# Local attention: the first head group's output matmuls move to the next trip, with one joint output copy and a Vector-engine evacuation of its turned probabilities

A Trainium2 kernel in raw Bass, reviewed for correctness before it was run.

## The reference

~~~python
import numpy as np
import jax
import jax.numpy as jnp
def _softmax(x, axis=-1):
    return jax.nn.softmax(x, axis=axis)
def _gelu(x):
    return jax.nn.gelu(x, approximate=True)
def _silu(x):
    return jax.nn.silu(x)
def _sigmoid(x):
    return jax.nn.sigmoid(x)
def _layernorm(x, axis=-1, eps=1e-05):
    m = jnp.mean(x, axis=axis, keepdims=True)
    v = jnp.var(x, axis=axis, keepdims=True)
    return (x - m) / jnp.sqrt(v + eps)
def _scatter_add(tgt, idx, src, axis=0):
    return tgt.at[idx].add(src)
def _segment_sum(src, seg, n):
    return jax.ops.segment_sum(src, seg, n)
kernel_name = 'mk_adaln_d1_jaxref_r8_f835c7'
def setup_inputs(seed: int=0):
    np.random.seed(seed)
    _w = jnp.asarray
    def _L0_attn_setup():
        import jax, jax.numpy as jnp
        import numpy as np
        HEADS, HEAD_SIZE, FREQS, MAX_PERIOD = (16, 64, 32, 1250)
        D_MODEL = 128
        NEG_INF = -1000000000.0
        def sinusoid_embedding(seq_len, frequencies, max_period):
            pos = np.arange(seq_len, dtype=np.float64)[:, None]
            idx = np.arange(frequencies)[None, :]
            inv_freq = max_period ** (-(idx // 2 * 2) / frequencies)
            angle = pos * inv_freq
            table = np.where(idx % 2 == 0, np.sin(angle), np.cos(angle))
            return table.astype(np.float32)
        def relative_causal(scores):
            L = scores.shape[-1]
            d = jnp.clip(jnp.arange(L)[:, None] - jnp.arange(L)[None, :], 0, L - 1)
            return jnp.take_along_axis(scores, d[None, None, :, :], axis=-1)
        key = jax.random.key(seed)
        ks = jax.random.split(key, 4)
        u = np.sqrt(3.0)
        inp = jax.random.normal(ks[0], (2, 256, D_MODEL), dtype=jnp.float32)
        qkv = jax.random.uniform(ks[1], (D_MODEL, 3, HEADS, HEAD_SIZE), jnp.float32, -u, u)
        q_bias = jnp.zeros((HEADS, HEAD_SIZE), jnp.float32)
        positional = jax.random.uniform(ks[2], (FREQS, HEADS, HEAD_SIZE), jnp.float32, -u, u)
        out_kernel = jax.random.uniform(ks[3], (HEADS * HEAD_SIZE, D_MODEL), jnp.float32, -u, u)
        out_bias = jnp.zeros((D_MODEL,), jnp.float32)
        return {'input': inp, 'qkv': qkv, 'q_bias': q_bias, 'positional': positional, 'out_kernel': out_kernel, 'out_bias': out_bias}
    _L0_attn_in = _L0_attn_setup()
    def _L0_ffn_setup():
        import jax, jax.numpy as jnp
        import numpy as np
        DIM = 128
        DEPTH = 2
        HEADS = 8
        DIM_HEAD = 64
        WINDOW = 64
        INNER = HEADS * DIM_HEAD
        HID = int(DIM * 4 * 2 / 3)
        B, N = (2, 1024)
        QK_SCALE = 8.0
        def shift_token(t):
            t1, t2 = jnp.split(t, 2, axis=-1)
            t2 = jnp.pad(t2, ((0, 0), (1, 0), (0, 0)))[:, :-1]
            return jnp.concatenate([t1, t2], axis=-1)
        def l2norm(t):
            return t / jnp.clip(jnp.linalg.norm(t, axis=-1, keepdims=True), 1e-12)
        def rotate_half(x):
            x1, x2 = jnp.split(x, 2, axis=-1)
            return jnp.concatenate([-x2, x1], axis=-1)
        def rotary_xpos(q, k):
            n = q.shape[-2]
            half_idx = jnp.arange(0, DIM_HEAD, 2, dtype=jnp.float32)
            inv_freq = 1.0 / 10000.0 ** (half_idx / DIM_HEAD)
            t = jnp.arange(n, dtype=jnp.float32)
            freqs = t[:, None] * inv_freq[None, :]
            freqs = jnp.concatenate([freqs, freqs], axis=-1)
            base = (half_idx + 0.4 * DIM_HEAD) / (1.4 * DIM_HEAD)
            power = (t - n // 2) / float(WINDOW // 2)
            scale = base[None, :] ** power[:, None]
            scale = jnp.concatenate([scale, scale], axis=-1)
            cos, sin = (jnp.cos(freqs), jnp.sin(freqs))
            q = q * cos * scale + rotate_half(q) * sin * scale
            k = k * cos / scale + rotate_half(k) * sin / scale
            return (q, k)
        def local_attention(q, k, v):
            b, h, n, d = q.shape
            w = n // WINDOW
            bq = q.reshape(b, h, w, WINDOW, d) * QK_SCALE
            bk = k.reshape(b, h, w, WINDOW, d)
            bv = v.reshape(b, h, w, WINDOW, d)
            def look_around(t):
                p = jnp.pad(t, ((0, 0), (0, 0), (1, 0), (0, 0), (0, 0)))
                return jnp.concatenate([p[:, :, :w], p[:, :, 1:]], axis=3)
            bk, bv = (look_around(bk), look_around(bv))
            bt = jnp.arange(n).reshape(w, WINDOW)
            btp = jnp.pad(bt, ((1, 0), (0, 0)), constant_values=-1)
            btk = jnp.concatenate([btp[:w], btp[1:]], axis=1)
            sim = jnp.einsum('bhwid,bhwjd->bhwij', bq, bk)
            i = bt[:, :, None]
            j = btk[:, None, :]
            mask = (i < j) | (i > j + WINDOW) | (j == -1)
            sim = jnp.where(mask, -jnp.finfo(sim.dtype).max, sim)
            attn = jax.nn.softmax(sim, axis=-1)
            out = jnp.einsum('bhwij,bhwjd->bhwid', attn, bv)
            return out.reshape(b, h, n, d)
        def _layer(x, wqkv, qs, ksc, wo, lg, lb, w1, b1, w2, b2):
            b, n, _ = x.shape
            h = shift_token(x)
            qkv = h @ wqkv
            q, k, v = jnp.split(qkv, 3, axis=-1)
            to_heads = lambda t: t.reshape(b, n, HEADS, DIM_HEAD).transpose(0, 2, 1, 3)
            q, k, v = (to_heads(q), to_heads(k), to_heads(v))
            q = l2norm(q) * qs
            k = l2norm(k) * ksc
            q, k = rotary_xpos(q, k)
            o = local_attention(q, k, v)
            o = o.transpose(0, 2, 1, 3).reshape(b, n, INNER)
            x = x + o @ wo
            h = shift_token(x)
            mu = h.mean(-1, keepdims=True)
            var = h.var(-1, keepdims=True)
            h = (h - mu) / jnp.sqrt(var + 1e-05) * lg + lb
            h = h @ w1 + b1
            a, g = jnp.split(h, 2, axis=-1)
            h = a * jax.nn.gelu(g, approximate=False)
            x = x + h @ w2 + b2
            return x
        key = jax.random.key(seed)
        ks = jax.random.split(key, 6)
        return {'x': jax.random.normal(ks[0], (B, N, DIM), jnp.float32), 'wqkv': jax.random.normal(ks[1], (DEPTH, DIM, 3 * INNER), jnp.float32) * 0.02, 'q_scale': jnp.ones((DEPTH, DIM_HEAD), jnp.float32), 'k_scale': jnp.ones((DEPTH, DIM_HEAD), jnp.float32), 'wo': jax.random.normal(ks[2], (DEPTH, INNER, DIM), jnp.float32) * 0.02, 'ln_g': jnp.ones((DEPTH, DIM), jnp.float32), 'ln_b': jnp.zeros((DEPTH, DIM), jnp.float32), 'w1': jax.random.normal(ks[3], (DEPTH, DIM, 2 * HID), jnp.float32) * 0.02, 'b1': jnp.zeros((DEPTH, 2 * HID), jnp.float32), 'w2': jax.random.normal(ks[4], (DEPTH, HID, DIM), jnp.float32) * 0.02, 'b2': jnp.zeros((DEPTH, DIM), jnp.float32)}
    _L0_ffn_in = _L0_ffn_setup()
    _L0_c = _w((lambda *s: np.random.randn(*s).astype(np.float32) * 0.05)(4, 128))
    _L0_wmod = _w((lambda *s: np.random.randn(*s).astype(np.float32) * 0.05)(128, 6 * 128) * 128 ** (-0.5))
    _d = {'L0_attn_input': _L0_attn_in['input'], 'L0_attn_qkv': _L0_attn_in['qkv'], 'L0_attn_q_bias': _L0_attn_in['q_bias'], 'L0_attn_positional': _L0_attn_in['positional'], 'L0_attn_out_kernel': _L0_attn_in['out_kernel'], 'L0_attn_out_bias': _L0_attn_in['out_bias'], 'L0_ffn_wqkv': _L0_ffn_in['wqkv'], 'L0_ffn_q_scale': _L0_ffn_in['q_scale'], 'L0_ffn_k_scale': _L0_ffn_in['k_scale'], 'L0_ffn_wo': _L0_ffn_in['wo'], 'L0_ffn_ln_g': _L0_ffn_in['ln_g'], 'L0_ffn_ln_b': _L0_ffn_in['ln_b'], 'L0_ffn_w1': _L0_ffn_in['w1'], 'L0_ffn_b1': _L0_ffn_in['b1'], 'L0_ffn_w2': _L0_ffn_in['w2'], 'L0_ffn_b2': _L0_ffn_in['b2'], 'L0_c': _L0_c, 'L0_wmod': _L0_wmod}
    _x0 = _d['L0_attn_input']
    _d['L0_attn_input'] = jax.random.normal(jax.random.fold_in(jax.random.key(seed), 1), (4, 1024, 128), dtype=_x0.dtype)
    del _x0
    return _d
def reference(L0_attn_input, L0_attn_qkv, L0_attn_q_bias, L0_attn_positional, L0_attn_out_kernel, L0_attn_out_bias, L0_ffn_wqkv, L0_ffn_q_scale, L0_ffn_k_scale, L0_ffn_wo, L0_ffn_ln_g, L0_ffn_ln_b, L0_ffn_w1, L0_ffn_b1, L0_ffn_w2, L0_ffn_b2, L0_c, L0_wmod):
    def _L0_attn_ref(input, qkv, q_bias, positional, out_kernel, out_bias):
        import jax, jax.numpy as jnp
        import numpy as np
        HEADS, HEAD_SIZE, FREQS, MAX_PERIOD = (16, 64, 32, 1250)
        D_MODEL = 128
        NEG_INF = -1000000000.0
        def sinusoid_embedding(seq_len, frequencies, max_period):
            pos = np.arange(seq_len, dtype=np.float64)[:, None]
            idx = np.arange(frequencies)[None, :]
            inv_freq = max_period ** (-(idx // 2 * 2) / frequencies)
            angle = pos * inv_freq
            table = np.where(idx % 2 == 0, np.sin(angle), np.cos(angle))
            return table.astype(np.float32)
        def relative_causal(scores):
            L = scores.shape[-1]
            d = jnp.clip(jnp.arange(L)[:, None] - jnp.arange(L)[None, :], 0, L - 1)
            return jnp.take_along_axis(scores, d[None, None, :, :], axis=-1)
        b, s, x = input.shape
        n, h = (HEADS, HEAD_SIZE)
        w = qkv * (3.0 * x * h * n) ** (-0.25)
        q, k, v = jnp.einsum('bsx,xAnh->Abnsh', input, w)
        q = q + q_bias[:, None, :]
        a = jnp.einsum('bnqh,bnkh->bnqk', q, k) * h ** (-0.5)
        sins = jnp.asarray(np.sqrt(2.0) * sinusoid_embedding(s, FREQS, MAX_PERIOD))
        emb = jnp.einsum('sf,fnh->nsh', sins, positional * FREQS ** (-0.5))
        pos_scores = jnp.einsum('bnqh,nvh->bnqv', q, emb) * h ** (-0.5)
        a = a + relative_causal(pos_scores)
        mask = jnp.tril(jnp.ones((s, s), dtype=bool))
        a = jax.nn.softmax(jnp.where(mask, a, NEG_INF), axis=-1)
        o = jnp.einsum('bnqk,bnkh->bqnh', a, v).reshape(b, s, n * h)
        fan_in, fan_out = out_kernel.shape
        out = o @ (out_kernel * (fan_in * fan_out) ** (-0.25)) + out_bias
        return out
    def _L0_ffn_ref(x, wqkv, q_scale, k_scale, wo, ln_g, ln_b, w1, b1, w2, b2):
        import jax, jax.numpy as jnp
        import numpy as np
        DIM = 128
        DEPTH = 2
        HEADS = 8
        DIM_HEAD = 64
        WINDOW = 64
        INNER = HEADS * DIM_HEAD
        HID = int(DIM * 4 * 2 / 3)
        B, N = (2, 1024)
        QK_SCALE = 8.0
        def shift_token(t):
            t1, t2 = jnp.split(t, 2, axis=-1)
            t2 = jnp.pad(t2, ((0, 0), (1, 0), (0, 0)))[:, :-1]
            return jnp.concatenate([t1, t2], axis=-1)
        def l2norm(t):
            return t / jnp.clip(jnp.linalg.norm(t, axis=-1, keepdims=True), 1e-12)
        def rotate_half(x):
            x1, x2 = jnp.split(x, 2, axis=-1)
            return jnp.concatenate([-x2, x1], axis=-1)
        def rotary_xpos(q, k):
            n = q.shape[-2]
            half_idx = jnp.arange(0, DIM_HEAD, 2, dtype=jnp.float32)
            inv_freq = 1.0 / 10000.0 ** (half_idx / DIM_HEAD)
            t = jnp.arange(n, dtype=jnp.float32)
            freqs = t[:, None] * inv_freq[None, :]
            freqs = jnp.concatenate([freqs, freqs], axis=-1)
            base = (half_idx + 0.4 * DIM_HEAD) / (1.4 * DIM_HEAD)
            power = (t - n // 2) / float(WINDOW // 2)
            scale = base[None, :] ** power[:, None]
            scale = jnp.concatenate([scale, scale], axis=-1)
            cos, sin = (jnp.cos(freqs), jnp.sin(freqs))
            q = q * cos * scale + rotate_half(q) * sin * scale
            k = k * cos / scale + rotate_half(k) * sin / scale
            return (q, k)
        def local_attention(q, k, v):
            b, h, n, d = q.shape
            w = n // WINDOW
            bq = q.reshape(b, h, w, WINDOW, d) * QK_SCALE
            bk = k.reshape(b, h, w, WINDOW, d)
            bv = v.reshape(b, h, w, WINDOW, d)
            def look_around(t):
                p = jnp.pad(t, ((0, 0), (0, 0), (1, 0), (0, 0), (0, 0)))
                return jnp.concatenate([p[:, :, :w], p[:, :, 1:]], axis=3)
            bk, bv = (look_around(bk), look_around(bv))
            bt = jnp.arange(n).reshape(w, WINDOW)
            btp = jnp.pad(bt, ((1, 0), (0, 0)), constant_values=-1)
            btk = jnp.concatenate([btp[:w], btp[1:]], axis=1)
            sim = jnp.einsum('bhwid,bhwjd->bhwij', bq, bk)
            i = bt[:, :, None]
            j = btk[:, None, :]
            mask = (i < j) | (i > j + WINDOW) | (j == -1)
            sim = jnp.where(mask, -jnp.finfo(sim.dtype).max, sim)
            attn = jax.nn.softmax(sim, axis=-1)
            out = jnp.einsum('bhwij,bhwjd->bhwid', attn, bv)
            return out.reshape(b, h, n, d)
        def _layer(x, wqkv, qs, ksc, wo, lg, lb, w1, b1, w2, b2):
            b, n, _ = x.shape
            h = shift_token(x)
            qkv = h @ wqkv
            q, k, v = jnp.split(qkv, 3, axis=-1)
            to_heads = lambda t: t.reshape(b, n, HEADS, DIM_HEAD).transpose(0, 2, 1, 3)
            q, k, v = (to_heads(q), to_heads(k), to_heads(v))
            q = l2norm(q) * qs
            k = l2norm(k) * ksc
            q, k = rotary_xpos(q, k)
            o = local_attention(q, k, v)
            o = o.transpose(0, 2, 1, 3).reshape(b, n, INNER)
            x = x + o @ wo
            h = shift_token(x)
            mu = h.mean(-1, keepdims=True)
            var = h.var(-1, keepdims=True)
            h = (h - mu) / jnp.sqrt(var + 1e-05) * lg + lb
            h = h @ w1 + b1
            a, g = jnp.split(h, 2, axis=-1)
            h = a * jax.nn.gelu(g, approximate=False)
            x = x + h @ w2 + b2
            return x
        for l in range(DEPTH):
            x = _layer(x, wqkv[l], q_scale[l], k_scale[l], wo[l], ln_g[l], ln_b[l], w1[l], b1[l], w2[l], b2[l])
        return x
    x = L0_attn_input
    mod = (_silu(L0_c) @ L0_wmod).reshape(L0_c.shape[0], 6, 1, -1)
    sa, ca, ga, sb, cb, gb = (mod[:, 0], mod[:, 1], mod[:, 2], mod[:, 3], mod[:, 4], mod[:, 5])
    ga = (2 * (ga >= 0) - 1) * jnp.maximum(jnp.abs(ga), 0.25)
    gb = (2 * (gb >= 0) - 1) * jnp.maximum(jnp.abs(gb), 0.25)
    h = _layernorm(x, axis=-1) * (1 + ca) + sa
    x = x + ga * _L0_attn_ref(h, L0_attn_qkv, L0_attn_q_bias, L0_attn_positional, L0_attn_out_kernel, L0_attn_out_bias)
    h = _layernorm(x, axis=-1) * (1 + cb) + sb
    x = x + gb * _L0_ffn_ref(h, L0_ffn_wqkv, L0_ffn_q_scale, L0_ffn_k_scale, L0_ffn_wo, L0_ffn_ln_g, L0_ffn_ln_b, L0_ffn_w1, L0_ffn_b1, L0_ffn_w2, L0_ffn_b2)
    return x
_drawn_inputs = setup_inputs
def setup_inputs(seed=0):
    import zlib
    import numpy as np
    out = dict(_drawn_inputs(seed))
    spreads = {'L0_attn_q_bias': (0.0, 0.8),
     'L0_attn_out_bias': (0.0, 0.342),
     'L0_ffn_q_scale': (1.0, 0.6),
     'L0_ffn_k_scale': (1.0, 0.6),
     'L0_ffn_ln_g': (1.0, 0.6),
     'L0_ffn_ln_b': (0.0, 0.8),
     'L0_ffn_b1': (0.0, 0.8),
     'L0_ffn_b2': (0.0, 0.8)}
    factors = {'L0_attn_qkv': 3.264,
     'L0_attn_positional': 8.0,
     'L0_attn_out_kernel': 3.253,
     'L0_ffn_wqkv': 8.0,
     'L0_ffn_wo': 7.963,
     'L0_ffn_w1': 8.0,
     'L0_ffn_w2': 8.0}
    for name, (base, spread) in spreads.items():
        noise = np.random.default_rng([zlib.crc32(name.encode()), seed]).standard_normal(out[name].shape)
        drawn = base * np.exp(spread * noise) if base else spread * noise
        out[name] = jnp.asarray(drawn.astype(out[name].dtype))
    for name, factor in factors.items():
        out[name] = (out[name] * factor).astype(out[name].dtype)
    return out
~~~

## The kernel before

This version passed the check below.

Parts that the change does not touch are left out, as marked.

~~~python
import numpy as np
import concourse.bass as bass
from concourse import mybir
from contextlib import ExitStack, contextmanager
F32 = mybir.dt.float32
F32R = mybir.dt.float32r
BF16 = mybir.dt.bfloat16
ALU = mybir.AluOpType
ACT = mybir.ActivationFunctionType
AX = mybir.AxisListType
P = 128
B, S, D = 4, 1024, 128
H, DH, FREQS = 16, 64, 32
PAIRS = H // 2
TILES = S // P
CH = 512
DEPTH = 2
LH, LD = 8, 64
WIN = 64
HID = int(D * 4 * 2 / 3)
NHID = -(-HID // P)
BIG = -1e30
QKV_C = (3.0 * D * DH * H) ** -0.25
OUT_C = (H * DH * D) ** -0.25
ZW = S + 4
STEPS = [(c, j) for c in range(S // CH) for j in range(4 * (c + 1))]
PIECES = [(i, 0, min(P * (i + 1), CH)) for i in range(TILES)] + [(i, CH, P * (i + 1) - CH) for i in range(4, TILES)]
NS, NPC = len(STEPS), len(PIECES)
# ... lines 29 to 31 left out
def semaphores(nc, suffix=""):
    held = []
    def sem(name):
        held.append(nc.alloc_semaphore(name=name + suffix))
# ... lines 36 to 41 left out
def add_mod_and_weights(nc, m, i, scratch):
    with ExitStack() as ctx:
        sb = lambda n, s, d=F32: ctx.enter_context(nc.sbuf_tensor(n, s, d))
        ps = lambda n, s: ctx.enter_context(nc.psum_tensor(n, s, F32))
# ... lines 46 to 65 left out
        NC = 8
# ... lines 67 to 148 left out
def add_layernorm(nc, m, name, src, scale, shift, dst):
    N = B * S // CH
    with ExitStack() as ctx:
        sb = lambda n, s, d=F32: ctx.enter_context(nc.sbuf_tensor(f"{name}_{n}", s, d))
        ps = lambda n, s: ctx.enter_context(nc.psum_tensor(f"{name}_{n}", s, F32))
# ... lines 154 to 204 left out
        def _(act):
# ... lines 206 to 212 left out
            if dst == "split":
                for n in range(N):
                    act.wait_ge(mod_ready, n + 1)
                    act.activation(m.HH[:, n, :], dev[:, n, :], ACT.Copy).then_inc(hi_ready, 1)
        @block.gpsimd
        def _(pool):
# ... lines 219 to 222 left out
def add_attention(nc, m, i, scratch, dinv):
    ITERS = PAIRS // 2 * B
    PREP, SLOT = 10, 4
    with ExitStack() as ctx:
        sb = lambda n, s, d=F32: ctx.enter_context(nc.sbuf_tensor(n, s, d))
        ps = lambda n, s=(P, CH): ctx.enter_context(nc.psum_tensor(n, list(s), F32))
# ... lines 229 to 276 left out
        PROJ = [("q", 0, 0), ("q", 0, 1), ("k", 0, 0), ("k", 0, 1), ("q", 1, 0), ("q", 1, 1),
                ("v", 0, 0), ("v", 0, 1), ("vt", 0, 0), ("vt", 0, 1)]
        PROJ_AT = [(0, 1), (0, 3), (0, 7), (0, 9), (0, 11), (1, 1), (1, 3), (1, 5), (1, 7), (1, 10)]
        QH_AT = [(0, 3), (0, 5), (1, 3), (1, 5)]
        BY_POOL = [0, 4, 8]
        BY_DVE = [s for s in range(NS) if s not in BY_POOL]
        MAX_AT = [1, 1, 2, 2, 3, 3, 4, 5, 6, 6, 7, 7]
        MROW_AT, RCP_AT, OUT_AT = 8, 4, (4, 6)
        def pieces_at(s):
            return [p for p in range(NPC) if MAX_AT[p] == s]
        SUM_AT, NORM_AT = (2, 5), 9
# ... lines 288 to 344 left out
        def _(pe):
# ... lines 346 to 384 left out
            def scores(s, slot, t):
# ... lines 386 to 395 left out
                mm.then_inc(st_ready, 1)
            def outputs(s, n, q, e, k, g):
                c, j = STEPS[s]
                if j == 0:
# ... lines 400 to 427 left out
            with pe.Fori(0, ITERS) as it:
                for q in range(2):
                    g = 2 * it + q
                    for e in range(2):
                        n = 2 * g + e
                        nxt = (2 * q + e + 1) % SLOT
                        for s in range(NS):
# ... lines 435 to 462 left out
                            if s > 0:
                                outputs(s - 1, n, q, e, 2 * n + STEPS[s - 1][0], g)
                            else:
                                outputs(NS - 1, n - 1, q if e else 1 - q, 1 - e, None, None)
                            for p in []:
                                max_piece(p, nxt, n + 1)
            pe.wait_ge(pt_ready, 2 * NS * PAIRS * B + 1)
            outputs(NS - 1, 2 * PAIRS * B - 1, 1, 1, None, None)
            pe.wait_ge(wo_in[1], 16 * ITERS + 16)
            for c in range(2):
# ... lines 473 to 477 left out
        def _(act):
            def project(n, p, before):
# ... lines 480 to 482 left out
                if what == "k":
                    for h in range(2):
                        act.activation(kh[2 * p + h][0:DH, x], g0[DH * h:DH * h + DH, :], ACT.Copy, scale=QKV_C)\
                           .then_inc(kh_ready, 1)
                elif what == "v":
                    act.activation(vt[:, x], g0[:, :], ACT.Copy, scale=QKV_C).then_inc(g0_by_act, 1)
                elif what == "vt":
                    act.activation(vh[p][:, 4 * c:4 * c + 4, 0:3:2, :],
                                   g0[:, :].rearrange("p (t h d) -> p t h d", t=4, h=2), ACT.Copy).then_inc(vh_ready, 1)
            def q_high(r, p, before):
                x = slice(CH * (r % 2), CH * (r % 2) + CH)
                act.wait_ge(qsum_ready, 4 * before + r + 1)
                act.activation(qh[2 * p + r // 2][0:96, x], qf[0:96, r % 2, :], ACT.Copy).then_inc(qh_ready, 1)
            def exp(s, n):
                c, j = STEPS[s]
# ... lines 498 to 504 left out
            def chunk_out(n, e, c):
                act.wait_ge(pv_done, NS * n + (4 if c == 0 else NS) + 3)
                act.wait_ge(ot_ready, n + 2)
                act.activation(ou[e][:, CH * c:CH * c + CH], po[c][:, :], ACT.Copy).then_inc(ou_ready, 1)
            act.wait_ge(ready, 3)
            for n in range(PREP):
# ... lines 511 to 534 left out
        def _(dve):
# ... lines 536 to 586 left out
            T = slice(DH, DH + FREQS)
# ... lines 588 to 641 left out
        def _(pool):
# ... lines 643 to 651 left out
            def position_sum(r, projected, before):
                T = slice(DH, DH + FREQS)
# ... lines 654 to 669 left out
            pool.memset(ot[:, :], 0.0)
            pool.sem_inc(pt_ready, 1)
            pool.sem_inc(pv_done, 2)
            pool.sem_inc(pl_by_dve, 3)
            pool.sem_inc(ou_ready, 1)
            pool.sem_inc(ot_ready, 2)
            pool.sem_inc(den_in, 16)
            pool.sem_inc(rb_in, 16)
            pool.memset(rb[:, :], 0.0).then_inc(ready, 1)
            pool.wait_ge(ready, 3)
# ... lines 680 to 688 left out
                        r = 2 * e
                        before = (ot_ready, n + 2)
                        for s in range(NS):
                            if s in BY_POOL:
                                low_part(s, n, before)
                                before = low_parts(n, s)
                            if s in SUM_AT:
                                k = SUM_AT.index(s)
                                position_sum(r + k, g + 1, before)
                                q_low(r + k, 1 - q, g + 1)
                                before = (ql_ready, 4 * (g + 1) + r + k + 1)
                            if s == NORM_AT:
                                if e == 1:
                                    pool.wait_ge(g1_ready, 4 * g + 4)
                                normalise(n - 1, 1 - e, before)
                                before = (ot_ready, n + 3)
            last = 2 * PAIRS * B - 1
            normalise(last, 1, (ot_ready, last + 2))
def add_local_attention(nc, m, i, layer):
    NT, X = B * TILES, 4
    NIT = NT // X
    KW = 192
    GH = 4
    with ExitStack() as ctx:
        sb = lambda n, s, d=F32: ctx.enter_context(nc.sbuf_tensor(f"{n}_l{layer}", s, d))
        ps = lambda n, s=(P, CH): ctx.enter_context(nc.psum_tensor(f"{n}_l{layer}", list(s), F32))
        sem = ctx.enter_context(semaphores(nc, f"_l{layer}"))
        w32 = sb("w32", [P, 3 * CH])
        wh = sb("wh", [P, 3 * CH], F32R)
        wl = sb("wl", [P, 3 * CH], F32R)
        wo = sb("lwo", [P, LH // 2, P])
        tab = sb("tab", [P, TILES, 2, 2, LD])
        scl = sb("scl", [P, 2, 2, LD])
        zt = sb("zt", [P, 2, 2, P], F32R)
        qk = sb("qk", [P, 2, 2, CH])
        t1 = sb("t1", [P, 2, CH])
        t2 = sb("t2", [P, 2, CH])
        sq = sb("sq", [P, 2, CH])
        ss = sb("ss", [P, 2 * LH])
        nhalf = sb("nhalf", [P, 2 * LH])
        r = sb("r", [P, X, 2 * LH])
        qT = sb("qT", [P, LH // 2, P])
        kT = sb("kT", [P, 2, LH // 2, KW])
        v = sb("v", [P, 4, CH])
        pb = sb("pb", [P, 2, GH, 2 * P])
        mx = sb("mx", [P, 2, GH])
        nm = sb("nm", [P, 2, GH])
        sums = sb("sums", [P, 2, GH])
        rs = sb("rs", [P, 2, GH])
        pT = sb("pT", [P, 2, CH])
        oT = sb("oT", [P, LH // 2, P])
        qk_ps = ps("qk_ps", (P, 2, CH))
        s_ps = ps("s_ps", (P, 2, CH))
        v_ps, ta_ps, tb_ps, o_ps = ps("v_ps"), ps("ta_ps"), ps("tb_ps"), ps("o_ps")
        loaded, tabs, w_split, ready = sem("loaded"), sem("tabs"), sem("w_split"), sem("lready")
        zt_hi, zt_ready = sem("zt_hi"), sem("zt_ready")
        qk_ready, qk_copied, sq_ready, summed, ss_ready, r_ready = (
            sem("qk_ready"), sem("qk_copied"), sem("sq_ready"), sem("summed"), sem("ss_ready"), sem("r_ready"))
        cos_done, sin_done, turned, rot_ready = sem("cos_done"), sem("sin_done"), sem("turned"), sem("rot_ready")
        v_ready, v_read = sem("v_ready"), sem("v_read")
        ta_ready, ta_read, tb_ready, tb_read, kT_ready, halo = (
            sem("ta_ready"), sem("ta_read"), sem("tb_ready"), sem("tb_read"), sem("kT_ready"), sem("halo"))
        s_ready, mx_done, nm_ready, exp_done, rs_ready, pn_ready = (
            sem("s_ready"), sem("lmx_done"), sem("nm_ready"), sem("exp_done"), sem("rs_ready"), sem("pn_ready"))
        o_ready, oT_ready, wo_ready, z_done = sem("o_ready"), sem("oT_ready"), sem("wo_ready"), sem("z_done")
        block = ctx.enter_context(nc.Block())
        def zoff(it, x):
            k = x // X
            turn = (it + (NIT + k)) & (NIT - 1) if k else it
            return (turn >> 1) * ZW + (turn & 1) * (X * P) + P * (x % X)
        def tile_in_batch(it, x):
            k = x // X
            turn = (it + (NIT + k)) & (NIT - 1) if k else it
            return (turn & 1) * X + x % X
        def table(a, T, d):
            w = d.stop - d.start
            if isinstance(T, int):
                src = tab[:, T:T + 1, a, :, d]
            else:
                src = tab[:, bass.ds(T, 1), a, :, d]
            return src.rearrange("p o b d -> p (o b) d").unsqueeze(2).broadcast_to([P, 2, LH, w])
        @block.sync
        def _(sp):
            sp.dma_start(w32[:, :], i["wqkv"][layer]).then_inc(loaded, 16)
            sp.dma_start(wo[:, :, :], i["lwo"][layer].rearrange("(q p) d -> p q d", p=P)).then_inc(loaded, 16)
            sp.dma_start(tab[:, :, :, :, :], i["rot"]).then_inc(loaded, 16)
            sp.dma_start(scl[:, :, :, :].rearrange("p a b d -> p (a b d)"),
                         i["qkscale"][layer:layer + 1].broadcast_to([P, 4 * LD])).then_inc(loaded, 16)
        @block.tensor
        def _(pe):
            def project(slot_ring):
                zh, zl = zt[:, slot_ring, 0, :], zt[:, slot_ring, 1, :]
                for n in range(3):
                    if n == 2:
                        yield
                    w = slice(CH * n, CH * n + CH)
                    out = qk_ps[:, n, :] if n < 2 else v_ps[:, :]
                    pe.matmul(out, zh, wh[:, w], start=True, stop=False)
                    pe.matmul(out, zh, wl[:, w], start=False, stop=False)
                    mm = pe.matmul(out, zl, wh[:, w], start=False, stop=True)
                    if n:
                        mm.then_inc(qk_ready if n == 1 else v_ready, 1)
                yield
            def scores(g, ring, mask):
                for e in range(2):
                    pe.matmul(s_ps[:, e, 0:2 * KW], m.identb[:, :], mask, start=True, stop=True)
                    for s in range(2):
                        rows = slice(LD * e, LD * e + LD)
                        mm = pe.matmul(s_ps[:, e, KW * s:KW * s + KW], qT[rows, 2 * g + s, :], kT[rows, ring, 2 * g + s, :],
                                       start=False, stop=True, skip_group_check=True)
                mm.then_inc(s_ready, 1)
            def turn_probs(g, s):
                bank, sm_ = (ta_ps, ta_ready) if s == 0 else (tb_ps, tb_ready)
                for e in range(2):
                    for a in range(2):
                        mm = pe.transpose(bank[:, P * (2 * e + a):P * (2 * e + a) + P],
                                          pb[:, g, 2 * s + e, P * a:P * a + P], m.ident[:, :])
                mm.then_inc(sm_, 1)
            def outputs(g, s, cur, prev):
                for e in range(2):
                    h = GH * g + 2 * s + e
                    d = slice(LD * h, LD * h + LD)
                    out = o_ps[LD * e:LD * e + LD, P * (2 * g + s):P * (2 * g + s) + P]
                    pe.matmul(out, v[:, prev, d], pT[:, s, 2 * P * e:2 * P * e + P], start=True, stop=False)
                    mm = pe.matmul(out, v[:, cur, d], pT[:, s, 2 * P * e + P:2 * P * e + 2 * P], start=False, stop=True)
                return mm
            def turn_qk():
                for n, (bank, sm_) in enumerate(((ta_ps, ta_ready), (tb_ps, tb_ready))):
                    for q in range(4):
                        mm = pe.transpose(bank[:, P * q:P * q + P], t1[:, n, P * q:P * q + P], m.ident[:, :])
                    mm.then_inc(sm_, 1)
            def finish_probs(t):
                pe.wait_ge(pn_ready, 2 * t + 1)
                pe.wait_ge(ta_read, 3 * t + 1)
                turn_probs(1, 0)
                pe.wait_ge(tb_read, 2 * t + 1)
                turn_probs(1, 1)
            def finish_outputs(t, cur, prev):
                pe.wait_ge(oT_ready, 2 * t + 1)
                pe.wait_ge(ta_read, 3 * t + 2)
                outputs(1, 0, cur, prev)
                pe.wait_ge(tb_read, 2 * t + 2)
                outputs(1, 1, cur, prev).then_inc(o_ready, 1)
            def product(t, last=False):
                pe.wait_ge(oT_ready, 2 * t + 2)
                if last:
                    pe.wait_ge(z_done, t + 1)
                else:
                    pe.wait_ge(v_read, t + 3)
                for q in range(4):
                    mm = pe.matmul(v_ps[:, 0:P], wo[:, q, :], oT[:, q, :], start=(q == 0), stop=(q == 3))
                mm.then_inc(wo_ready, 1)
            pe.wait_ge(w_split, 2)
            pe.wait_ge(ready, 2)
            for k in range(2):
                pe.wait_ge(zt_ready, k + 1)
                if k == 1:
                    pe.wait_ge(qk_copied, 1)
                    pe.wait_ge(v_read, 1)
                for _ in project(k):
                    pass
            pe.wait_ge(rot_ready, 1)
            turn_qk()
            with pe.Fori(0, NIT) as it:
                for x in range(X):
                    t = it * X + x
                    mask = m.lmask[:, bass.ds(it & 1, 1), :].rearrange("p a w -> p (a w)") if x == 0 else m.lmask[:, 1, :]
                    pe.wait_ge(ta_read, 3 * t + 1)
                    pe.wait_ge(kT_ready, t + 1)
                    pe.wait_ge(halo, t + 1)
                    pe.wait_ge(exp_done, 2 * t + 1)
                    scores(0, x % 2, mask)
                    finish_probs(t)
                    nxt = project(x % 2)
                    pe.wait_ge(zt_ready, t + 3)
                    pe.wait_ge(qk_copied, t + 2)
                    next(nxt)
                    pe.wait_ge(v_read, t + 2)
                    pe.wait_ge(z_done, t + 1)
                    next(nxt)
                    finish_outputs(t, (x + 3) % 4, (x + 2) % 4)
                    pe.wait_ge(exp_done, 2 * t + 2)
                    scores(1, x % 2, mask)
                    product(t)
                    pe.wait_ge(rot_ready, t + 2)
                    pe.wait_ge(ta_read, 3 * t + 2)
                    pe.wait_ge(tb_read, 2 * t + 2)
                    turn_qk()
                    pe.wait_ge(pn_ready, 2 * t + 2)
                    pe.wait_ge(ta_read, 3 * t + 3)
                    turn_probs(0, 0)
                    pe.wait_ge(kT_ready, t + 2)
                    turn_probs(0, 1)
                    pe.wait_ge(oT_ready, 2 * t + 2)
                    pe.wait_ge(ta_read, 3 * t + 4)
                    outputs(0, 0, x, (x + 3) % 4)
                    pe.wait_ge(tb_read, 2 * t + 3)
                    outputs(0, 1, x, (x + 3) % 4).then_inc(o_ready, 1)
            finish_probs(NT)
            finish_outputs(NT, 3, 2)
            product(NT, last=True)
        @block.scalar
        def _(act):
            def exps(g, t, ring):
                act.wait_ge(nm_ready, 2 * t + g + 1)
                for e in range(2):
                    for s in range(2):
                        h = GH * g + 2 * s + e
                        ins = act.activation(pb[:, g, 2 * s + e, 64:2 * P], s_ps[:, e, KW * s:KW * s + KW], ACT.Exp,
                                             bias=nm[:, g, 2 * e + s:2 * e + s + 1], scale=r[:, ring, h:h + 1],
                                             accum_out=sums[:, g, 2 * s + e:2 * s + e + 1])
                ins.then_inc(exp_done, 1)
            def from_ta(dst, use):
                act.wait_ge(ta_ready, use)
                act.activation(dst, ta_ps[:, :], ACT.Copy).then_inc(ta_read, 1)
            def out_group(g, count):
                act.wait_ge(o_ready, count)
                act.activation(oT[:, 2 * g:2 * g + 2, :].rearrange("p q t -> p (q t)"),
                               o_ps[:, 2 * P * g:2 * P * g + 2 * P], ACT.Copy).then_inc(oT_ready, 1)
            def copy_qk(count, ring):
                act.wait_ge(qk_ready, count)
                act.activation(qk[:, ring, :, :], qk_ps[:, :, :], ACT.Copy).then_inc(qk_copied, 1)
            def square(count, ring):
                act.wait_ge(qk_copied, count)
                act.activation(sq[:, :, :], qk[:, ring, :, :], ACT.Square).then_inc(sq_ready, 1)
            def take_v(t1_, slot):
                act.wait_ge(v_ready, t1_)
                act.activation(v[:, slot, :], v_ps[:, :], ACT.Copy).then_inc(v_read, 1)
            def take_qk(use, t1_, ring):
                from_ta(qT[:, :, :].rearrange("p q t -> p (q t)"), use)
                act.wait_ge(tb_ready, use)
                act.activation(kT[:, ring, :, 64:KW], tb_ps[:, :].rearrange("p (q t) -> p q t", q=4), ACT.Copy)\
                   .then_inc(kT_ready, 1)
            act.wait_ge(ready, 2)
            copy_qk(1, 0)
            take_v(1, 0)
            square(1, 0)
            copy_qk(2, 1)
            take_v(2, 1)
            act.wait_ge(ss_ready, 1)
            square(2, 1)
            take_qk(1, 1, 0)
            with act.Fori(0, NIT) as it:
                for x in range(X):
                    t = it * X + x
                    from_ta(pT[:, 0, :], 3 * t + 2)
                    exps(0, t, x)
                    act.wait_ge(rot_ready, t + 1)
                    copy_qk(t + 3, x % 2)
                    out_group(1, 2 * t + 1)
                    take_v(t + 3, (x + 2) % 4)
                    act.wait_ge(ss_ready, t + 2)
                    square(t + 3, x % 2)
                    take_qk(3 * t + 3, t + 2, (x + 1) % 2)
                    exps(1, t, x)
                    from_ta(pT[:, 0, :], 3 * t + 4)
                    act.wait_ge(wo_ready, t + 1)
                    out_group(0, 2 * t + 2)
            from_ta(pT[:, 0, :], 3 * NT + 2)
            out_group(1, 2 * NT + 1)
        @block.vector
        def _(dve):
            def split_tile(off, ring, count):
                z = m.Z[:, bass.ds(off, P)] if not isinstance(off, int) else m.Z[:, off:off + P]
                dve.tensor_copy(zt[:, ring, 0, :], z).then_inc(zt_hi, 1)
                dve.wait_ge(zt_hi, count)
                dve.tensor_tensor(zt[:, ring, 1, :], z, zt[:, ring, 0, :].bitcast(F32), ALU.subtract).then_inc(zt_ready, 1)
            def turn_cos(T, count, ring):
                dve.wait_ge(qk_copied, count)
                dve.tensor_tensor(t1[:, :, :].rearrange("p n (h d) -> p n h d", d=LD),
                                  qk[:, ring, :, :].rearrange("p n (h d) -> p n h d", d=LD),
                                  table(0, T, slice(0, LD)), ALU.mult).then_inc(cos_done, 1)
            def squares(count):
                dve.wait_ge(sq_ready, count)
                dve.tensor_reduce(ss[:, :], sq[:, :, :].rearrange("p n (h d) -> p (n h) d", d=LD), AX.X, ALU.add)\
                   .then_inc(summed, 1)
                dve.wait_ge(summed, count)
                dve.tensor_scalar(ss[:, :], ss[:, :], 1e-24, None, ALU.max).then_inc(ss_ready, 1)
            def turn(count):
                dve.wait_ge(cos_done, count)
                dve.wait_ge(sin_done, count)
                dve.tensor_tensor(t1[:, :, :], t1[:, :, :], t2[:, :, :], ALU.add).then_inc(turned, 1)
            def normalise_k(ring, count):
                dve.wait_ge(turned, count)
                dve.wait_ge(r_ready, count)
                k = t1[:, 1, :].rearrange("p (h d) -> p h d", d=LD)
                dve.tensor_tensor(k, k, r[:, ring, LH:2 * LH].unsqueeze(2).broadcast_to([P, LH, LD]), ALU.mult)\
                   .then_inc(rot_ready, 1)
            def take_halo(ring, count):
                dve.wait_ge(kT_ready, count)
                dve.tensor_copy(kT[:, 1 - ring, :, 0:64], kT[:, ring, :, P:KW]).then_inc(halo, 1)
            def maxima(g, t, ring):
                dve.wait_ge(s_ready, 2 * t + g + 1)
                dve.tensor_reduce(mx[:, g, :].rearrange("p (e s) -> p e s", e=2),
                                  s_ps[:, :, 0:2 * KW].rearrange("p e (s w) -> p e s w", s=2), AX.X, ALU.max).then_inc(mx_done, 1)
                dve.wait_ge(mx_done, 2 * t + g + 1)
                rq = r[:, ring, GH * g:GH * g + GH].rearrange("p (s e) -> p e s", e=2)
                dve.scalar_tensor_tensor(out=nm[:, g, :].rearrange("p (e s) -> p e s", e=2),
                                         in0=mx[:, g, :].rearrange("p (e s) -> p e s", e=2), scalar=-1.0, in1=rq,
                                         op0=ALU.mult, op1=ALU.mult).then_inc(nm_ready, 1)
            def reciprocal(g, count):
                dve.wait_ge(exp_done, count)
                dve.reciprocal(rs[:, g, :], sums[:, g, :]).then_inc(rs_ready, 1)
            def from_tb(use):
                dve.wait_ge(tb_ready, use)
                dve.tensor_copy(pT[:, 1, :], tb_ps[:, :]).then_inc(tb_read, 1)
            def add_to_z(off, t):
                dve.wait_ge(wo_ready, t + 1)
                for rows, o in ((slice(0, 64), 0), (slice(64, P), 1)):
                    z = m.Z[rows, bass.ds(off + o, P)] if not isinstance(off, int) else m.Z[rows, off + o:off + o + P]
                    ins = dve.tensor_tensor(z, z, v_ps[rows, 0:P], ALU.add)
                ins.then_inc(z_done, 1)
            dve.wait_ge(loaded, 64)
            dve.tensor_copy(wh[:, :], w32[:, :]).then_inc(w_split, 1)
            dve.wait_ge(w_split, 1)
            dve.tensor_tensor(wl[:, :], w32[:, :], wh[:, :].bitcast(F32), ALU.subtract).then_inc(w_split, 1)
            dve.memset(pb[:, :, :, 0:P], 0.0)
            dve.memset(pb[:, :, :, P:2 * P], 0.0)
            dve.memset(oT[:, :, :], 0.0)
            dve.memset(v[:, 2:4, :], 0.0)
            dve.memset(kT[:, 0, :, 0:64], 0.0)
            dve.memset(sums[:, 1, :], 1.0)
            for a in range(2):
                tt = tab[:, :, a, :, :]
                dve.tensor_tensor(tt, tt, scl[:, a, :, :].unsqueeze(1).broadcast_to([P, TILES, 2, LD]), ALU.mult)\
                   .then_inc(tabs, 1)
            dve.memset(nhalf[:, :], -0.5).then_inc(ready, 1)
            split_tile(0, 0, 1)
            split_tile(P, 1, 2)
            dve.wait_ge(tabs, 2)
            turn_cos(0, 1, 0)
            squares(1)
            dve.wait_ge(v_ready, 1)
            split_tile(2 * P, 0, 3)
            turn(1)
            normalise_k(0, 1)
            dve.wait_ge(r_ready, 1)
            squares(2)
            take_halo(0, 1)
            with dve.Fori(0, NIT) as it:
                for x in range(X):
                    t = it * X + x
                    reciprocal(1, 2 * t + 1)
                    dve.wait_ge(ta_ready, 3 * t + 1)
                    dve.wait_ge(tb_ready, 3 * t + 1)
                    turn_cos(tile_in_batch(it, x + 1), t + 2, (x + 1) % 2)
                    maxima(0, t, x)
                    from_tb(3 * t + 2)
                    turn(t + 2)
                    normalise_k((x + 1) % X, t + 2)
                    reciprocal(0, 2 * t + 2)
                    maxima(1, t, x)
                    dve.wait_ge(r_ready, t + 2)
                    squares(t + 3)
                    add_to_z(zoff(it, x - 1), t)
                    split_tile(zoff(it, x + 3), (x + 1) % 2, t + 4)
                    take_halo((x + 1) % 2, t + 2)
                    from_tb(3 * t + 4)
            reciprocal(1, 2 * NT + 1)
            from_tb(3 * NT + 2)
            add_to_z((B - 1) * ZW + (TILES - 1) * P, NT)
        @block.gpsimd
        def _(pool):
            def norms(ring, count):
                pool.wait_ge(ss_ready, count)
                pool.tensor_tensor(r[:, ring, :], ss[:, :], nhalf[:, :], ALU.pow).then_inc(r_ready, 1)
            def normalise(g, count):
                pool.wait_ge(rs_ready, count)
                p = pb[:, g, :, 64:2 * P]
                pool.tensor_tensor(p, p, rs[:, g, :].unsqueeze(2).broadcast_to([P, GH, KW]), ALU.mult).then_inc(pn_ready, 1)
            def turn_sin(T, ring):
                q = qk[:, ring, :, :].rearrange("p n (h d) -> p n h d", d=LD)
                o = t2[:, :, :].rearrange("p n (h d) -> p n h d", d=LD)
                lo, hi = slice(0, LD // 2), slice(LD // 2, LD)
                pool.tensor_tensor(o[:, :, :, lo], q[:, :, :, hi], table(1, T, lo), ALU.mult)
                pool.tensor_tensor(o[:, :, :, hi], q[:, :, :, lo], table(1, T, hi), ALU.mult).then_inc(sin_done, 1)
            pool.sem_inc(exp_done, 1)
            pool.sem_inc(oT_ready, 1)
            pool.sem_inc(z_done, 1)
            pool.sem_inc(tb_read, 1)
            pool.sem_inc(ready, 1)
            pool.wait_ge(ready, 2)
            pool.wait_ge(tabs, 2)
            pool.wait_ge(qk_copied, 1)
            turn_sin(0, 0)
            norms(0, 1)
            norms(1, 2)
            with pool.Fori(0, NIT) as it:
                for x in range(X):
                    t = it * X + x
                    pool.wait_ge(r_ready, t + 2)
                    normalise(1, 2 * t + 1)
                    turn_sin(tile_in_batch(it, x + 1), (x + 1) % 2)
                    pool.wait_ge(sin_done, t + 2)
                    normalise(0, 2 * t + 2)
                    pool.wait_ge(pn_ready, 2 * t + 2)
                    norms((x + 2) % X, t + 3)
            normalise(1, 2 * NT + 1)
def add_mlp(nc, m, i, layer):
    with ExitStack() as ctx:
        sb = lambda n, s, d=F32: ctx.enter_context(nc.sbuf_tensor(f"{n}_m{layer}", s, d))
        ps = lambda n: ctx.enter_context(nc.psum_tensor(f"{n}_m{layer}", [P, CH], F32))
        sem = ctx.enter_context(semaphores(nc, f"_m{layer}"))
        w32 = sb("mw32", [P, 2 * HID])
        wh = sb("mwh", [P, 2 * HID], F32R)
        wl = sb("mwl", [P, 2 * HID], F32R)
        w2 = sb("w2", [P, NHID, D])
        gl = sb("gl", [P, NHID, CH])
        u = sb("u", [P, 2, NHID, CH])
        bank = [ps(f"b{k}") for k in range(2 * NHID)]
        y_ps = [ps(f"y{k}") for k in range(2)]
        loaded, w_split = sem("mloaded"), sem("mw_split")
        g_ready, a_ready, gelu_done, u_ready, y_ready, z_done = (
            sem("g_ready"), sem("a_ready"), sem("gelu_done"), sem("u_ready"), sem("y_ready"), sem("mz_done"))
        ms = [min(P, HID - P * j) for j in range(NHID)]
        block = ctx.enter_context(nc.Block())
        @block.sync
        def _(sp):
            sp.dma_start(w32[:, :], i["w1"][layer]).then_inc(loaded, 16)
            full = HID // P
            sp.dma_start(w2[:, 0:full, :], i["w2"][layer, 0:P * full].rearrange("(q p) d -> p q d", p=P)).then_inc(loaded, 16)
            sp.dma_start(w2[0:ms[-1], full, :], i["w2"][layer, P * full:HID]).then_inc(loaded, 16)
        @block.tensor
        def _(pe):
            def hidden(n, half, b, first):
                xh = m.HH[:, bass.ds(2 * b + half, 1), :].rearrange("p a w -> p (a w)")
                xl = m.HL[:, bass.ds(2 * b + half, 1), :].rearrange("p a w -> p (a w)")
                for j in range(NHID):
                    for k, sm_ in ((1, g_ready), (0, a_ready)):
                        w = slice(HID * k + P * j, HID * k + P * j + ms[j])
                        out = bank[2 * j + k][0:ms[j], :]
                        if not first:
                            pe.wait_ge(u_ready, NHID * n + j + 1 - NHID)
                        pe.matmul(out, wh[:, w], xh, start=True, stop=False)
                        pe.matmul(out, wh[:, w], xl, start=False, stop=False)
                        pe.matmul(out, wl[:, w], xh, start=False, stop=True).then_inc(sm_, 1)
            def down(n, half):
                pe.wait_ge(z_done, 2 * n + 2)
                for j in range(NHID):
                    pe.wait_ge(u_ready, NHID * n + j + 1)
                    mm = pe.matmul(y_ps[half][:, :], w2[0:ms[j], j, :], u[0:ms[j], half, j, :], start=(j == 0), stop=(j == NHID - 1))
                mm.then_inc(y_ready, 1)
            pe.wait_ge(loaded, 48)
# ... lines 1132 to 1152 left out
        def _(dve):
# ... lines 1154 to 1169 left out
            dve.tensor_tensor(wl[:, :], w32[:, :], wh[:, :].bitcast(F32), ALU.subtract).then_inc(w_split, 1)
            dve.sem_inc(z_done, 2)
            gate(0, 0)
            with dve.Fori(0, B) as b:
# ... lines 1174 to 1196 left out
def host_constants():
# ... lines 1198 to 1200 left out
    N = B * S // CH
# ... lines 1202 to 1235 left out
def build(nc, i, scratch, dinv, out):
    with ExitStack() as ctx:
        sb = lambda n, s, d=F32: ctx.enter_context(nc.sbuf_tensor(n, s, d))
# ... lines 1239 to 1253 left out
        with ExitStack() as att:
            m.HH = att.enter_context(nc.sbuf_tensor("HH", [P, 8, CH], F32R))
            m.HL = att.enter_context(nc.sbuf_tensor("HL", [P, 8, CH], F32R))
# ... lines 1257 to 1259 left out
        with ExitStack() as ffn:
            m.Z = ffn.enter_context(nc.sbuf_tensor("Z", [P, (B + 1) * ZW], F32))
# ... lines 1262 to 1265 left out
            for layer in range(DEPTH):
                add_local_attention(nc, m, i, layer)
                with ExitStack() as mlp:
                    m.HH = mlp.enter_context(nc.sbuf_tensor(f"HH{layer}", [P, 8, CH], F32R))
                    m.HL = mlp.enter_context(nc.sbuf_tensor(f"HL{layer}", [P, 8, CH], F32R))
# ... lines 1271 to 1275 left out
def kernel(**inputs):
# ... lines 1277 to 1307 left out
    for name, a in data.items():
        a = _np.ascontiguousarray(a)
        arrays[f"in_{name}_dram"] = a
        aps[name] = nc.dram_tensor(f"in_{name}_dram", a.shape, _mybir.dt.from_np(a.dtype), kind="ExternalInput").ap()
    scratch = nc.dram_tensor("split_weights", (PAIRS, P, 2 * 4 * P), F32, kind="Internal").ap()
    dinv = nc.dram_tensor("denominators", (2, S), F32, kind="Internal").ap()
    out = nc.dram_tensor("out_0_dram", (P, B * S), F32, kind="ExternalOutput").ap()
# ... lines 1315 to 1319 left out
~~~

## The change

The change takes the group-0 output matmuls off the tail of each trip, where the tensor engine had to wait for the probabilities it had just transposed. They now run at the head of the next trip, behind that trip's first score matmuls. Both head groups of a tile then sit in `o_ps` together, so one `take_out` copy replaces two `out_group` copies. The Vector engine evacuates the group-0 fill of `ta_ps` under a new semaphore `t0_read`, which relieves the scalar engine. `pT` instead of `oT` is zeroed for the empty first trip.

~~~diff
--- before.py
+++ after.py
@@ -747,8 +747,9 @@
         cos_done, sin_done, turned, rot_ready = sem("cos_done"), sem("sin_done"), sem("turned"), sem("rot_ready")
         v_ready, v_read = sem("v_ready"), sem("v_read")
         ta_ready, ta_read, tb_ready, tb_read, kT_ready, halo = (
             sem("ta_ready"), sem("ta_read"), sem("tb_ready"), sem("tb_read"), sem("kT_ready"), sem("halo"))
+        t0_read = sem("t0_read")
         s_ready, mx_done, nm_ready, exp_done, rs_ready, pn_ready = (
             sem("s_ready"), sem("lmx_done"), sem("nm_ready"), sem("exp_done"), sem("rs_ready"), sem("pn_ready"))
         o_ready, oT_ready, wo_ready, z_done = sem("o_ready"), sem("oT_ready"), sem("wo_ready"), sem("z_done")
         block = ctx.enter_context(nc.Block())
@@ -816,22 +817,27 @@
                 for n, (bank, sm_) in enumerate(((ta_ps, ta_ready), (tb_ps, tb_ready))):
                     for q in range(4):
                         mm = pe.transpose(bank[:, P * q:P * q + P], t1[:, n, P * q:P * q + P], m.ident[:, :])
                     mm.then_inc(sm_, 1)
+            def first_outputs(t, cur, prev):
+                pe.wait_ge(oT_ready, t + 1)
+                pe.wait_ge(t0_read, t + 1)
+                outputs(0, 0, cur, prev)
+                pe.wait_ge(tb_read, 2 * t + 1)
+                outputs(0, 1, cur, prev)
             def finish_probs(t):
                 pe.wait_ge(pn_ready, 2 * t + 1)
-                pe.wait_ge(ta_read, 3 * t + 1)
+                pe.wait_ge(t0_read, t + 1)
                 turn_probs(1, 0)
                 pe.wait_ge(tb_read, 2 * t + 1)
                 turn_probs(1, 1)
             def finish_outputs(t, cur, prev):
-                pe.wait_ge(oT_ready, 2 * t + 1)
-                pe.wait_ge(ta_read, 3 * t + 2)
+                pe.wait_ge(ta_read, 2 * t + 2)
                 outputs(1, 0, cur, prev)
                 pe.wait_ge(tb_read, 2 * t + 2)
                 outputs(1, 1, cur, prev).then_inc(o_ready, 1)
             def product(t, last=False):
-                pe.wait_ge(oT_ready, 2 * t + 2)
+                pe.wait_ge(oT_ready, t + 2)
                 if last:
                     pe.wait_ge(z_done, t + 1)
                 else:
                     pe.wait_ge(v_read, t + 3)
@@ -852,13 +858,14 @@
             with pe.Fori(0, NIT) as it:
                 for x in range(X):
                     t = it * X + x
                     mask = m.lmask[:, bass.ds(it & 1, 1), :].rearrange("p a w -> p (a w)") if x == 0 else m.lmask[:, 1, :]
-                    pe.wait_ge(ta_read, 3 * t + 1)
+                    pe.wait_ge(ta_read, 2 * t + 1)
                     pe.wait_ge(kT_ready, t + 1)
                     pe.wait_ge(halo, t + 1)
                     pe.wait_ge(exp_done, 2 * t + 1)
                     scores(0, x % 2, mask)
+                    first_outputs(t, (x + 3) % 4, (x + 2) % 4)
                     finish_probs(t)
                     nxt = project(x % 2)
                     pe.wait_ge(zt_ready, t + 3)
                     pe.wait_ge(qk_copied, t + 2)
@@ -870,21 +877,17 @@
                     pe.wait_ge(exp_done, 2 * t + 2)
                     scores(1, x % 2, mask)
                     product(t)
                     pe.wait_ge(rot_ready, t + 2)
-                    pe.wait_ge(ta_read, 3 * t + 2)
+                    pe.wait_ge(ta_read, 2 * t + 2)
                     pe.wait_ge(tb_read, 2 * t + 2)
                     turn_qk()
                     pe.wait_ge(pn_ready, 2 * t + 2)
-                    pe.wait_ge(ta_read, 3 * t + 3)
+                    pe.wait_ge(ta_read, 2 * t + 3)
                     turn_probs(0, 0)
                     pe.wait_ge(kT_ready, t + 2)
                     turn_probs(0, 1)
-                    pe.wait_ge(oT_ready, 2 * t + 2)
-                    pe.wait_ge(ta_read, 3 * t + 4)
-                    outputs(0, 0, x, (x + 3) % 4)
-                    pe.wait_ge(tb_read, 2 * t + 3)
-                    outputs(0, 1, x, (x + 3) % 4).then_inc(o_ready, 1)
+            first_outputs(NT, 3, 2)
             finish_probs(NT)
             finish_outputs(NT, 3, 2)
             product(NT, last=True)
         @block.scalar
@@ -900,12 +903,12 @@
                 ins.then_inc(exp_done, 1)
             def from_ta(dst, use):
                 act.wait_ge(ta_ready, use)
                 act.activation(dst, ta_ps[:, :], ACT.Copy).then_inc(ta_read, 1)
-            def out_group(g, count):
-                act.wait_ge(o_ready, count)
-                act.activation(oT[:, 2 * g:2 * g + 2, :].rearrange("p q t -> p (q t)"),
-                               o_ps[:, 2 * P * g:2 * P * g + 2 * P], ACT.Copy).then_inc(oT_ready, 1)
+            def take_out(t):
+                act.wait_ge(o_ready, t + 1)
+                act.wait_ge(wo_ready, t + 1)
+                act.activation(oT[:, :, :].rearrange("p q t -> p (q t)"), o_ps[:, :], ACT.Copy).then_inc(oT_ready, 1)
             def copy_qk(count, ring):
                 act.wait_ge(qk_ready, count)
                 act.activation(qk[:, ring, :, :], qk_ps[:, :, :], ACT.Copy).then_inc(qk_copied, 1)
             def square(count, ring):
@@ -934,19 +937,16 @@
                     from_ta(pT[:, 0, :], 3 * t + 2)
                     exps(0, t, x)
                     act.wait_ge(rot_ready, t + 1)
                     copy_qk(t + 3, x % 2)
-                    out_group(1, 2 * t + 1)
+                    take_out(t)
                     take_v(t + 3, (x + 2) % 4)
                     act.wait_ge(ss_ready, t + 2)
                     square(t + 3, x % 2)
                     take_qk(3 * t + 3, t + 2, (x + 1) % 2)
                     exps(1, t, x)
-                    from_ta(pT[:, 0, :], 3 * t + 4)
-                    act.wait_ge(wo_ready, t + 1)
-                    out_group(0, 2 * t + 2)
             from_ta(pT[:, 0, :], 3 * NT + 2)
-            out_group(1, 2 * NT + 1)
+            take_out(NT)
         @block.vector
         def _(dve):
             def split_tile(off, ring, count):
                 z = m.Z[:, bass.ds(off, P)] if not isinstance(off, int) else m.Z[:, off:off + P]
@@ -992,9 +992,9 @@
             def from_tb(use):
                 dve.wait_ge(tb_ready, use)
                 dve.tensor_copy(pT[:, 1, :], tb_ps[:, :]).then_inc(tb_read, 1)
             def add_to_z(off, t):
-                dve.wait_ge(wo_ready, t + 1)
+                dve.wait_ge(wo_ready, t + 2)
                 for rows, o in ((slice(0, 64), 0), (slice(64, P), 1)):
                     z = m.Z[rows, bass.ds(off + o, P)] if not isinstance(off, int) else m.Z[rows, off + o:off + o + P]
                     ins = dve.tensor_tensor(z, z, v_ps[rows, 0:P], ALU.add)
                 ins.then_inc(z_done, 1)
@@ -1003,9 +1003,9 @@
             dve.wait_ge(w_split, 1)
             dve.tensor_tensor(wl[:, :], w32[:, :], wh[:, :].bitcast(F32), ALU.subtract).then_inc(w_split, 1)
             dve.memset(pb[:, :, :, 0:P], 0.0)
             dve.memset(pb[:, :, :, P:2 * P], 0.0)
-            dve.memset(oT[:, :, :], 0.0)
+            dve.memset(pT[:, :, :], 0.0)
             dve.memset(v[:, 2:4, :], 0.0)
             dve.memset(kT[:, 0, :, 0:64], 0.0)
             dve.memset(sums[:, 1, :], 1.0)
             for a in range(2):
@@ -1042,8 +1042,10 @@
                     squares(t + 3)
                     add_to_z(zoff(it, x - 1), t)
                     split_tile(zoff(it, x + 3), (x + 1) % 2, t + 4)
                     take_halo((x + 1) % 2, t + 2)
+                    dve.wait_ge(ta_ready, 3 * t + 4)
+                    dve.tensor_copy(pT[:, 0, :], ta_ps[:, :]).then_inc(t0_read, 1)
                     from_tb(3 * t + 4)
             reciprocal(1, 2 * NT + 1)
             from_tb(3 * NT + 2)
             add_to_z((B - 1) * ZW + (TILES - 1) * P, NT)
@@ -1065,8 +1067,10 @@
             pool.sem_inc(exp_done, 1)
             pool.sem_inc(oT_ready, 1)
             pool.sem_inc(z_done, 1)
             pool.sem_inc(tb_read, 1)
+            pool.sem_inc(t0_read, 1)
+            pool.sem_inc(wo_ready, 1)
             pool.sem_inc(ready, 1)
             pool.wait_ge(ready, 2)
             pool.wait_ge(tabs, 2)
             pool.wait_ge(qk_copied, 1)
~~~

## The check

The check is the build for the chip, then a run in the instruction-level simulator with its race detector on. The run must end, and the outputs must be finite and agree with the reference within bounds. The ways it can end:

A. it passes
B. a data race: two accesses to the same memory (SBUF, PSUM or DRAM) that nothing orders, a PSUM bank conflict among them
C. a semaphore race: a wait that different increments can meet, or an increment or clear that is not ordered with a wait and can change what the wait sees
D. deadlock or hang: instructions wait on each other for ever, whether the build finds the cycle, the simulator stops, or the run times out
E. NaN or inf turns up in an output or on the way
F. wrong values: finite, but they differ from the reference by more than the check allows
G. a read of memory that was never written or still holds another tile's data, or an access out of bounds
H. the build refuses the kernel: no space, an operand or instruction that the hardware rules do not allow, or a check of the builder such as low-precision accumulation
I. the chip stops the program with an error

## The review, before the run

Let t be the trip number and NT the number of tiles.

**`ta_ps`, the bank whose readers were split.** This place deserves the least trust. The tensor engine still fills it three times per trip, so `ta_ready` reads 3t+1 at the start of trip t, then 3t+2, 3t+3 and 3t+4.
- Fill 3t+2 is read by the scalar engine. `ta_read` goes from 2t+1 to 2t+2, and `turn_qk` waits for 2t+2.
- Fill 3t+3 is read by `take_qk`, giving 2t+3. `turn_probs(0, 0)` waits for 2t+3.
- Fill 3t+4 is read by the Vector engine, which takes `t0_read` from t+1 to t+2. The next trip's `turn_probs(1, 0)` waits for that through `pe.wait_ge(t0_read, t + 1)` at the new t.
- `qT` is covered by `pe.wait_ge(ta_read, 2 * t + 1)`, which counts the preceding `take_qk`.

**`pT[:, 0]`, now written by two engines.**
- The scalar write waits for `ta_ready` 3t+2. That transpose follows `outputs(0, 0)` in tensor program order.
- The Vector write waits for 3t+4. That transpose follows `outputs(1, 0)`, which itself waited for `ta_read` 2t+2, so the two writes are ordered as well.
- The next scalar write lies behind the `t0_read` wait.
- `pT[:, 1]` has the Vector engine as its only writer. `tb_read` 2t+1 and 2t+2 guard the two reads.

**`o_ps` and `oT`.**
- `o_ready` rises once per trip, and `take_out(t)` waits for t+1.
- `oT_ready` starts at 1 and becomes t+2 after `take_out(t)`. `first_outputs` waits for t+1 before it overwrites the bank, and `product` waits for t+2.
- The next `take_out` waits for `wo_ready` t+1, which is 1 from Pool plus t products, so `oT` is free.
- The wait dropped from `finish_outputs` is held by `first_outputs` just before it.
- Each start/stop pair in `o_ps` closes before the next opens, so a later start clears bits and no sums.

**`wo_ready` offset.** Pool adds 1, so product t yields t+2. `add_to_z` was moved to t+2 to match.

**Initial increments.** `t0_read` and `wo_ready` are raised by Pool before its `ready` increment. The tensor and scalar engines wait for `ready` 2. The first Vector increment of `t0_read` follows a tensor transpose, so it comes after Pool's.

**`v` ring.** Trip t reads slots (x+3)%4 and (x+2)%4, and `take_v` refills (x+2)%4 in the same trip. The scalar engine runs `take_out(t)` first. Its `o_ready` wait comes after both output groups, so the slot is free.

**First trip.**
- `first_outputs(0, 3, 2)` reads the zeroed `pT` and the zeroed `v[:, 2:4]`, and group 1 reads zeroed `pb`.
- The matmuls cover all 512 columns and both partition halves of `o_ps`. `take_out(0)` therefore defines the whole of `oT`, and the dropped `oT` memset is not missed.
- The add into the last Z tile adds zeros, as before.

**Tail.**
- `first_outputs(NT, 3, 2)` needs `t0_read` NT+1, `oT_ready` NT+1 and `tb_read` 2NT+1, all reached by the last trip.
- `finish_outputs(NT)` needs `ta_read` 2NT+2, supplied by the last `from_ta`.
- `take_out(NT)` needs `o_ready` NT+1 and `wo_ready` NT+1.
- The last add needs `wo_ready` NT+2. Every total matches.

**Deadlock.** The new Vector wait for `ta_ready` 3t+4 stands before an existing wait for `tb_ready` 3t+4, which the tensor engine posts later. That transpose needs `pn_ready` 2t+2 and `ta_read` 2t+3, and both come from work the Vector engine has already released. The tensor head of trip t+1 needs only finished trip-t work and its own `pn_ready`. No cycle was found.

**Waits that disappeared from the scalar tail.** The next scalar instruction waits for `ta_ready` 3(t+1)+2, which is later in tensor order than anything dropped. `s_ps` reuse stays behind `exp_done` 2t+1.

**Build and numerics.** One more semaphore, an fp32 PSUM-to-SBUF copy on the Vector engine and the same arithmetic per tile. The Trainium skill's PSUM page allows the Vector engine such reads, provided no other engine is in that bank and quadrant. The waits above ensure that.

Chances: A 92%, B 2.5%, C 1.5%, D 1.5%, E 0.5%, F 1%, G 0.5%, H 0.4%, I 0.1%.

Forecast: A

## The result

The version passed the check.

## Which parts matter

Each of these was run through the same check:

- the change without its part at lines 827 to 856 (from `pe.wait_ge(oT_ready, 2 * t + 1)`) of the kernel before: deadlocked ("DeadlockException: Deadlock detected! / simulate(): machine quiescent with 9 timeline(s) still parked — deadlock: /   core 0 I-3846: parked on SemWait { wait: SyncWait { sync_type: semaphore, id: 119, ant_name: Some("ta_read_l0"), wait_mode: sem_ge_reg, wait_value: None, wait_reg: Some("PE_tmp_3842") }, receive_overhead_ns: 12 }")

## Why

The change holds because the waits on every counter whose increments changed were made to match, and each buffer it touches has a wait between its users.

**`ta_ps`.** The tensor engine still fills it three times per trip, so `ta_ready` reaches 3t+2, 3t+3 and 3t+4 in trip t.
- The scalar engine now reads only the first two fills, so `ta_read` is 2t+1 at the head of trip t and 2t+3 at its end.
- The Vector engine reads the third fill with `dve.tensor_copy(pT[:, 0, :], ta_ps[:, :]).then_inc(t0_read, 1)`.
- The next overwrite, `turn_probs(1, 0)`, stands behind `pe.wait_ge(t0_read, t + 1)` in `first_outputs` and again in `finish_probs`.
- The scalar read of the second fill and the Vector read of the third are kept apart, because `turn_probs(0, 0)` waits for `pe.wait_ge(ta_read, 2 * t + 3)`.

**The run with a part left out bears on these counts.** It restored the old waits in `finish_outputs`, in `product` and at the loop head, while the scalar engine still raised `ta_read` only twice per trip.
- The trip-0 waits pass: the head needs 1 and `finish_outputs` needs 2.
- In trip 1 the restored head, `pe.wait_ge(ta_read, 3 * t + 1)`, needs 4, but trip 0 ends with 3.
- In code order this wait stands first in the tensor engine's trip, with `finish_probs(t)` after it. The fourth increment comes from the scalar engine's `from_ta(pT[:, 0, :], 3 * t + 2)`, which needs `ta_ready` 5 from that same `finish_probs`.
- So the tensor engine waits for the scalar engine, and the scalar engine waits for an instruction behind the tensor engine's wait. The message, a wait on `ta_read_l0` with a `PE_tmp` register, agrees.

**`pT[:, 0]`, two writers.**
- The scalar write needs `ta_ready` 3t+2, which is posted after `outputs(0, 0)` has read the old contents.
- The Vector write needs 3t+4, which is posted after `outputs(1, 0)`. That read waited for `ta_read` 2t+2, so the two writes are ordered too.
- Without the `t0_read` wait in `first_outputs`, its matmuls could read `pT` before the Vector copy (not run).

**`o_ps` and `oT`.** `take_out(t)` needs `o_ready` t+1, posted after both head groups. `first_outputs` of the next trip needs `oT_ready` t+2, so the bank is not overwritten under the copy. `act.wait_ge(wo_ready, t + 1)` keeps `oT` until the previous product has read it.

**`wo_ready`.** Pool adds 1, so product t yields t+2, and `add_to_z` waits for `wo_ready, t + 2`. Left at t+1, Pool's increment alone would have met that wait at t=0, and the Vector engine could have read `v_ps` before the product (not run).

**First trip.** `first_outputs(0, 3, 2)` reads `pT` before any copy into it. `dve.memset(pT[:, :, :], 0.0)` covers that. Without it the matmul would read unwritten memory (not run).

**Not settled.** Only the waits in `finish_outputs`, in `product` and at the loop head were put back to the old ones, all together; the other renumbered waits were not tested so. The need for `t0_read`, the `wo_ready` offset and the `pT` memset rests on reading the code. The message prints one of nine parked timelines. Nothing shown says whether the change is faster.

## On a chip

The Trainium skill's PSUM page says that two engines on one bank and quadrant at the same time raise an error and can give wrong data. The code orders the tensor, scalar and Vector accesses to `ta_ps`, and the tensor and scalar accesses to `o_ps`, by semaphores, but no chip run is shown.

## The review in hindsight

The forecast was right. The deciding step was to list the three fills of `ta_ps` with the counter each reader raises: "Fill 3t+4 is read by the Vector engine, which takes `t0_read` from t+1 to t+2." From that, every `ta_read` wait follows as 2t+1, 2t+2 or 2t+3. The left-out run confirms that these numbers carry weight, since restoring the old ones at the loop head and in `finish_outputs` stalls the tensor engine on `ta_read`.

The review also closed the less visible points with lines of code. These are the order between the two writers of `pT[:, 0]`, the `oT_ready` wait that moved from `finish_outputs` to `first_outputs`, the `wo_ready` wait that moved into `take_out`, and the tail totals at NT. No real flaw was found. It did not say that the `t0_read` wait in `finish_probs` repeats the one in `first_outputs` just before it, but that changes nothing.

## What to carry to other kernels

When one reader of a shared bank moves to another engine with its own semaphore, the old semaphore gains fewer increments per trip, so recount every wait on it, including loop heads and tails. Write down, for each fill, who reads it and which counter that reader raises. A wait left on the old multiplier can pass the first trip and stall the second, as the counts for the run with the old `3 * t` waits show.
